# A change to a kernel

A Trainium2 kernel in raw Bass. Each change is traced through the code before it is run; then its result is given, and at the end why.

## The inputs

The reference program's inputs, by name, type and shape:

~~~text
L0_attn_a_inputs_q: float32 [8, 512, 256]
L0_attn_a_Wq: float32 [256, 256]
L0_attn_a_bq: float32 [256]
L0_attn_a_Wk: float32 [256, 256]
L0_attn_a_bk: float32 [256]
L0_attn_a_Wv: float32 [256, 256]
L0_attn_a_bv: float32 [256]
L0_attn_a_Wo: float32 [256, 256]
L0_attn_a_bo: float32 [256]
L0_attn_b_in_proj_w: float32 [1024, 256]
L0_attn_b_conv_w: float32 [512, 512, 4]
L0_attn_b_conv_b: float32 [512]
L0_attn_b_dt_w: float32 [512, 512]
L0_attn_b_dt_b: float32 [512]
L0_attn_b_A_log: float32 [512, 16]
L0_attn_b_D: float32 [512]
L0_attn_b_B_w: float32 [16, 512]
L0_attn_b_C_w: float32 [16, 512]
L0_attn_b_out_w: float32 [256, 512]
L0_ffn_Wr: float32 [256, 8]
L0_ffn_br: float32 [8]
L0_ffn_W1: float32 [8, 256, 512]
L0_ffn_b1: float32 [8, 512]
L0_ffn_W2: float32 [8, 512, 256]
L0_ffn_b2: float32 [8, 256]
~~~

## The kernel

This version passes the check below. Parts that the changes do not touch are left out, as marked.

~~~python
from contextlib import ExitStack
import concourse.bass as bass
from concourse import mybir
P = 128
BATCH, SEQ, D = 8, 512, 256
TOK = BATCH * SEQ
NCH = TOK // P
CPB = SEQ // P
KD = D // P
HEAD = 16
HPT = P // HEAD
E, HID = 8, 512
KH = HID // P
DI, NS, TAPS = 512, 16, 4
KI = DI // P
TILES = NCH + E - 1
TURNS = TILES // 2
XB = 8
XT = XB // 2
PAD = TAPS - 1
# ... lines 21 to 35 left out
Z_AT = (14, 18, 27, 30)
XT_AT = 1
U_AT = (3, 4, 7, 9)
TH_AT = (10, 11, 12, 13)
BCHI_AT = 14
ZTH_AT = (8, 10, 15)
GATE_AT = (8, 10, 15)
Z_BANK = (1, 1, 1, 0)
U_BANK = (0, 1, 0, 0)
POOL_C = (0, 2, 4, 6, 8, 10, 12, 14)
NPC, NVC = len(POOL_C), NS - len(POOL_C)
def pool_c(st):
    return sum(s < st for s in POOL_C)
AT_BANKS = ((6, 0, 3), (7, 3, 3), (1, 6, 2))
C_ID, C_TRI, C_ONE, C_BLK = 0, P, 2 * P, 3 * P
C_RST = 4 * P
C_THR = C_RST + E * NCH
C_DESC = C_THR + NCH
C_IOTA = C_DESC + E
C_STK = C_IOTA + 40
C_TOK = C_STK + 32
C_REG = C_TOK + NCH
C_ALL = C_REG + E
REGION = TOK + P
SPARE = TILES - NCH
# ... lines 61 to 67 stand in the diff
def build(nc, T):
    with ExitStack() as ctx:
        sems = {}
        def S(name):
            if name not in sems:
                sems[name] = ctx.enter_context(nc.semaphore(name))
            return sems[name]
        def sb(name, shape, dt=F32):
            return ctx.enter_context(nc.sbuf_tensor(name, shape, dt))
        x_all = sb("x", [P, NCH, XW])
        x = x_all[:, :, 0:D]
        mean, rstd, pmax = [x_all[:, :, i] for i in (X_MEAN, X_RSTD, X_PMAX)]
        cst = sb("cst", [P, C_ALL])
        stats = sb("stats", [P, NCH, 6])
        nw = [sb(f"nw{i}", [P, NCH]) for i in range(4)]
        ident = cst[:, C_ID:C_ID + P]
        tri, ones = cst[:, C_TRI:C_TRI + P], cst[:, C_ONE:C_ONE + P]
        blk = cst[:, C_BLK:C_BLK + P]
        heads = cst[:, C_BLK:C_BLK + P].rearrange("p (h m) -> p h m", h=HPT)[:, :, 0]
        tapw = sb("tapw", [P, TAPS, KD, DI])
        zw = sb("zw", [P, KD, DI])
        dtw = sb("dtw", [P, KI, DI])
        bcw = sb("bcw", [P, KI, 2 * NS])
        outw = sb("outw", [P, KI, D])
        a_neg = sb("a_neg", [P, KI, NS])
# ... lines 93 to 97 left out
        wr = sb("wr", [P, KD, E])
# ... lines 99 to 104 left out
        AR = 33800
        arena = sb("arena", [P, AR])
        class Space:
            def __init__(self, at):
                self.at = at
            def take(self, n):
                v = arena[:, self.at:self.at + n]
                self.at += n
                assert self.at <= AR, self.at
                return v
        fs = Space(0)
# ... lines 116 to 119 left out
        s = Space(FEED)
# ... lines 121 to 132 left out
        a_v = s.take(CPB * KD * (P + 1)).rearrange("p (c k n) -> p c k n", c=CPB, k=KD)
        a_kv = s.take(KD * (P + HPT)).rearrange("p (k n) -> p k n", k=KD)
        a_nr = s.take(CPB * KD * HPT)
        a_o = s.take(CPB * D).rearrange("p (c d) -> p c d", c=CPB)
        a_ot = s.take(KD * SEQ).rearrange("p (k t) -> p k t", k=KD)
        s = Space(4 * KD * HID)
        r_lg, r_eq, r_ex, r_oh, r_pm, r_tot, r_cum = [s.take(NCH * E) for _ in range(7)]
        r_mx, r_se, r_m2, r_pf = [s.take(NCH) for _ in range(4)]
        r_tl, r_te, r_w, r_run = [s.take(E) for _ in range(4)]
        r_te40 = s.take(40)
        r_cmp = r_lg
        r_cmp2 = arena[:, 4 * KD * HID:4 * KD * HID + 40 * E]
        assert s.at <= 6 * KD * HID
        s = Space(E * KD * HID + 6 * KH * D)
        f_xn = [s.take(2 * D).rearrange("p (c d) -> p c d", c=2) for _ in range(2)]
        s0 = Space(0)
        f_xn += [s0.take(2 * D).rearrange("p (c d) -> p c d", c=2) for _ in range(NXB - 2)]
        f_xt = [s.take(2 * D).rearrange("p (k t) -> p k t", k=KD) for _ in range(2)]
        LATE1, LATE2 = (0, 1, 4, 5), (6, 7)
        assert s.at == E * KD * HID + E * KH * D
        s = Space(FEED)
        pad = s.take(XW)
        t_x = [s.take(XW) for _ in range(XB)]
        t_n = [s.take(D) for _ in range(2)]
        t_xt = [s.take(KD * P).rearrange("p (k t) -> p k t", k=KD) for _ in range(2)]
# ... lines 158 to 166 stand in the diff
        m_w = s.take(KI * SEQ).rearrange("p (k t) -> p k t", k=KI)
        m_xn = s.take(CPB * D).rearrange("p (c d) -> p c d", c=CPB)
        m_xt = s.take(KD * (SEQ + PAD)).rearrange("p (k t) -> p k t", k=KD)
        m_a = [s.take(KI * SEQ).rearrange("p (k t) -> p k t", k=KI) for _ in range(2)]
        m_b = [s.take(KI * SEQ).rearrange("p (k t) -> p k t", k=KI) for _ in range(4)]
        m_q = s.take(KI * SEQ).rearrange("p (k t) -> p k t", k=KI)
        m_y = s.take(KI * SEQ).rearrange("p (k t) -> p k t", k=KI)
        m_c = [s.take(SEQ) for _ in range(2)]
        m_bc = [sb(f"m_bc{i}", [4 * NS, SEQ], F32R) for i in range(2)]
        ps = [ctx.enter_context(nc.psum_tensor(f"ps{i}", [P, 512], F32)) for i in range(8)]
        xs = [nc.dram_tensor(f"sorted_rows{r}", (E * REGION + SPARE * P, XW), F32, kind="Internal").ap() for r in range(2)]
        x_mid = nc.dram_tensor("residual", (TOK, D), F32, kind="Internal").ap()
        block = ctx.enter_context(nc.Block())
        def done(r, par):
            return r * (TURNS + 1 - par)
        def turn_bank(r, u):
            return TURN_BANKS[r][2 * u >= GROUPS[r][1][0]][u % 2]
        def row(c):
            return ds(c, 1) if not isinstance(c, int) else slice(c, c + 1)
        def load_w1(eng, r, e):
            eng.dma_start(w1[:, e], T["W1"][e].rearrange("(k p) h -> p k h", p=P)).then_inc(S(f"ld_ffn{r}"), 16)
        def load_w2(eng, r, e):
            eng.dma_start(w2[:, e], T["W2"][e].rearrange("(k p) d -> p k d", p=P)).then_inc(S(f"ld_ffn{r}"), 16)
        def load_ffn(eng, r):
            for e in range(E):
                if e not in LATE1:
                    load_w1(eng, r, e)
                if e not in LATE2:
                    load_w2(eng, r, e)
            eng.dma_start(b2, T["b2"].partition_broadcast(P)).then_inc(S(f"ld_ffn{r}"), 16)
        def load_late(eng, r):
            eng.wait_ge(S(f"f{r}_tab"), 1)
            for e in LATE1:
                load_w1(eng, r, e)
            for e in LATE2:
                load_w2(eng, r, e)
        LD_FFN = 16 * (2 * E + 1)
        @block.sync
        def _(sp):
            xin = T["x"].rearrange("b (c p) d -> p b c d", p=P)
            for b in range(BATCH):
                if b == 1:
# ... lines 209 to 221 stand in the diff
                                       min_val=0, max_val=E * REGION + (SPARE - 1) * P)
                    return xs[r][ds(r0, P)]
                load_late(sp, r)
                sp.wait_ge(S("pad"), 2 * r + 2)
                for e in range(E):
                    r0 = sp.value_load(end_row[0:1, e:e + 1], min_val=e * REGION, max_val=e * REGION + TOK)
                    sp.dma_start(xs[r][ds(r0, P)], pad).then_inc(S(f"f{r}_pad"), 16)
                sp.dma_start(xs[r][E * REGION:].rearrange("(n p) d -> p n d", p=P),
                             pad.unsqueeze(1).to_broadcast([P, SPARE, XW])).then_inc(S(f"f{r}_pad"), 16)
                def load(k, kmod, par):
                    if not (isinstance(k, int) and k < XT):
                        sp.wait_ge(S(f"f{r}_st{par}"), 16 * (k - XT + 1))
                    sp.dma_start(t_x[2 * kmod + par], at(2 * k + par)).then_inc(S(f"f_x{2 * kmod + par}"), 16)
                sp.wait_ge(S(f"f{r}_scat"), 16 * NCH)
                sp.wait_ge(S(f"f{r}_pad"), 16 * (E + 1))
                for k in range(XT):
                    load(k, k, 0)
                    load(k, k, 1)
                whole = TURNS // XT
                with sp.Fori(1, whole) as i:
                    for m in range(XT):
                        load(XT * i + m, m, 0)
                        load(XT * i + m, m, 1)
                for k in range(XT * whole, TURNS + 1):
                    load(k, k % XT, 0)
# ... lines 247 to 249 left out
            sp.wait_ge(S("f0_st0"), 16 * (TURNS + 1))
            sp.wait_ge(S("f0_st1"), 16 * TURNS)
            for b in range(BATCH):
                sp.dma_start(x[:, b * CPB:(b + 1) * CPB, :],
                             x_mid[b * SEQ:(b + 1) * SEQ].rearrange("(c p) d -> p c d", p=P))\
                    .then_inc(S(f"ld_mid{min(b, 1)}"), 16)
            sp.wait_ge(S("m_xupd"), 2 * BATCH)
            load_ffn(sp, 1)
            tiles_loop(1)
            sp.wait_ge(S("f1_st0"), 16 * (TURNS + 1))
            sp.wait_ge(S("f1_st1"), 16 * TURNS)
        @block.gpsimd
        def _(g):
# ... lines 263 to 271 left out
            def a_bias(b):
                g.wait_ge(S("a_xn"), b + 1)
                xv = x[:, ds(CPB * b, CPB) if not isinstance(b, int) else slice(CPB * b, CPB * b + CPB), :]
# ... lines 275 to 279 left out
            def scatter(r, g_):
                g.wait_ge(S(f"f{r}_pos"), g_ + 1)
                g.wait_ge(S("tok"), 1)
                for c in range(*GROUPS[r][g_]):
                    g.indirect_dma_start(out=xs[r], out_offset=bass.IndirectOffsetOnAxis(ap=pos[:, c:c + 1], axis=0),
                                         in_=x_all[:, c, :], in_offset=None).then_inc(S(f"f{r}_scat"), 16)
            def send_tiles(r):
                for j in range(TILES):
# ... lines 288 to 290 left out
                    g.indirect_dma_start(out=x_mid if r == 0 else T["out"].rearrange("b s d -> (b s) d"),
# ... lines 292 to 308 left out
                            g.wait_ge(S("m_cs"), NPC * b + pool_c(st) + 1)
                            g.tensor_tensor(m_b[st % 4], m_b[st % 4], m_c[pool_c(st) % 2].unsqueeze(1).to_broadcast([P, KI, SEQ]),
                                            ALU.mult).then_inc(S("m_cp"), 1)
                    g.wait_ge(S("m_c"), NVC * b + n + 2 - pool_c(n + 2))
                    g.wait_ge(S("m_cp"), NPC * b + pool_c(n + 2))
                    g.wait_ge(S("m_nsum"), (NS // 2) * b + p)
                    g.tensor_tensor(m_q, m_b[n % 4], m_b[(n + 1) % 4], ALU.add).then_inc(S("m_q"), 1)
            pairs(0)
            with g.Fori(1, BATCH) as b:
                pairs(b)
            scatter(1, 0)
            g.wait_ge(S("m_xupd"), 2 * BATCH)
            padding(1)
            scatter(1, 1)
            send_tiles(1)
        @block.scalar
        def _(a):
            a.dma_start(wqkv[:, :, 0:D], T["Wq"].rearrange("(k p) n -> p k n", p=P)).then_inc(S("ld_a"), 16)
            a.dma_start(wqkv[:, :, D:2 * D], T["Wk"].rearrange("(k p) n -> p k n", p=P)).then_inc(S("ld_a"), 16)
            a.dma_start(wqkv[:, :, 2 * D:3 * D], T["Wv"].rearrange("(k p) n -> p k n", p=P)).then_inc(S("ld_a"), 16)
            a.dma_start(wo, T["Wo"].rearrange("(k p) n -> p k n", p=P)).then_inc(S("ld_a"), 16)
            a.dma_start(bkv, T["bkv"].partition_broadcast(P)).then_inc(S("ld_a"), 16)
            a.dma_start(bo, T["bo"].partition_broadcast(P)).then_inc(S("ld_a"), 16)
            a.dma_start(bq, T["bq"]).then_inc(S("ld_a"), 16)
            a.dma_start(wr[:, :, :], T["Wr"].rearrange("(k p) e -> p k e", p=P)).then_inc(S("ld_r"), 16)
# ... lines 334 to 343 stand in the diff
                    a.wait_ge(S("a_kvp"), CPB * b)
                for k in range(KD):
                    last = a.activation(a_xt[:, k, :], ps[k][:, :], ACT.Copy)
                last.then_inc(S("a_xt"), 1)
            def attention(b, before, more):
                a.wait_ge(S("a_q"), b + 1)
                if not (isinstance(b, int) and b == 0):
                    a.wait_ge(S("a_qf"), b)
                for k in range(KD):
# ... lines 353 to 358 stand in the diff
                if not (isinstance(b, int) and b == 0):
                    a.wait_ge(S("a_kf"), b)
                a.activation(a_ek, a_k, ACT.Exp).then_inc(S("a_ek"), 1)
                if more:
                    xt_copy(b + 1)
            def o_copy(b):
                a.wait_ge(S("a_otr"), b + 1)
                if not (isinstance(b, int) and b == 0):
                    a.wait_ge(S("a_ymm"), b)
                for k in range(KD):
                    last = a.activation(a_ot[:, k, :], ps[2 + k][:, :], ACT.Copy)
                last.then_inc(S("a_ot"), 1)
            a.wait_ge(S("ld_a"), 16 * 7)
            xt_copy(0)
            attention(0, False, True)
            with a.Fori(1, BATCH - 1) as b:
                attention(b, True, True)
            attention(BATCH - 1, True, False)
            o_copy(BATCH - 1)
            def route_unit(r, u):
                a.wait_ge(S(f"f{r}_tr"), u + 1)
                if u >= 2:
                    a.wait_ge(S(f"f{r}_lgmm"), u - 1)
                a.activation(f_xt[u % 2], ps[turn_bank(r, u)][:, :].rearrange("p (k t) -> p k t", k=KD), ACT.Copy)\
                    .then_inc(S(f"f{r}_xt"), 1)
            def route_exp(r, g_):
# ... lines 385 to 404 stand in the diff
                    a.activation(mvec[:, 1, :], mvec[:, 1, :], ACT.Copy, scale=0.5).then_inc(S("m_aexp"), 1)
                else:
                    route_exp(1, 0)
                    for u in range(GROUPS[1][1][0] // 2, NCH // 2):
                        route_unit(1, u)
                    route_exp(1, 1)
                def xt(par, n):
                    a.wait_ge(S(f"f_tr{par}"), n + 1 + done(r, par))
                    a.wait_ge(S(f"f_h{par}"), n + done(r, par))
                    a.activation(t_xt[par], ps[par][:, 0:KD * P].rearrange("p (k t) -> p k t", k=KD), ACT.Copy)\
                        .then_inc(S(f"f_xt{par}"), 1)
                def relu(e, par, n):
                    a.wait_ge(S(f"f_ht{par}"), n + 1 + done(r, par))
                    a.wait_ge(S(f"f_ymm{par}"), n + done(r, par))
                    for k in range(KH):
                        last = a.activation(t_ht[par][:, k, :], ps[4 + par][:, k * P:(k + 1) * P], ACT.Relu,
                                            bias=b1t[:, row(e), k:k + 1].rearrange("p a b -> p (a b)"))
                    last.then_inc(S(f"f_relu{par}"), 1)
                def expert(j):
                    return a.value_load(tile_e[0:1, ds(j, 1)] if not isinstance(j, int) else tile_e[0:1, j:j + 1],
                                        min_val=0, max_val=E - 1)
                H = TILES // 2
                a.wait_ge(S(f"f{r}_tab"), 1)
                xt(0, 0)
# ... lines 429 to 441 left out
            def m_xtcopy(n):
                a.wait_ge(S("m_tr"), n + 1)
                a.wait_ge(S("m_zmm"), KI * n)
                for k in range(KD):
                    last = a.activation(m_xt[:, k, PAD:], ps[k][:, :], ACT.Copy)
                last.then_inc(S("m_xt"), 1)
            def m_uevac(n, par, o):
                a.wait_ge(S("m_umm"), KI * n + o + 1)
                if not (isinstance(n, int) and n < 2):
# ... lines 451 to 457 left out
            def m_bchi(n, par):
                a.wait_ge(S("m_bcmm"), n + 1)
                a.activation(m_bc[par][0:2 * NS, :], ps[0][0:2 * NS, :], ACT.Copy).then_inc(S("m_bchi"), 1)
# ... lines 461 to 463 left out
            def m_sigmoid(n, par):
                a.wait_ge(S("m_th"), KI * n + KI)
                a.activation(m_dt[par], m_dt[par], ACT.Copy, bias=0.5, scale=0.5).then_inc(S("m_dt0"), 1)
# ... lines 467 to 479 left out
            def m_scan(b, par, more):
                def decays(st):
                    n = NS * b + st
                    if not (isinstance(b, int) and n < 2):
# ... lines 484 to 489 left out
                for st in range(NS):
# ... lines 491 to 495 left out
                    a.activation(m_b[st % 4], m_b[st % 4], ACT.Copy, bias=1e-6).then_inc(S("m_eps"), 1)
                    if st in POOL_C:
                        a.wait_ge(S("m_cb"), n + 1)
                        i = pool_c(st)
                        if not (isinstance(b, int) and NPC * b + i < 2):
                            a.wait_ge(S("m_cp"), NPC * b + i - 1)
                        a.activation(m_c[i % 2], ps[3][:, :], ACT.Copy).then_inc(S("m_cs"), 1)
# ... lines 503 to 521 left out
        def _(v):
# ... lines 523 to 531 left out
            def layer_norm_scales(lo=0, hi=NCH):
                me, m2e, mo, m2o = [stats[:, lo:hi, i] for i in (1, 2, 4, 5)]
                d, q, var, t = [w[:, lo:hi] for w in nw]
# ... lines 535 to 537 left out
                v.tensor_scalar(mean[:, lo:hi], q, 0.5, None, ALU.mult)
# ... lines 539 to 541 left out
                y = rstd[:, lo:hi]
# ... lines 543 to 550 left out
            def first_stats(lo, hi):
                for c in range(lo, hi):
                    last = row_stats(c)
                link(last)
                layer_norm_scales(lo, hi)
            def a_norm(b):
                if not (isinstance(b, int) and b == 0):
# ... lines 558 to 561 left out
            def a_kvbias(b):
                if not (isinstance(b, int) and b == 0):
# ... lines 564 to 575 left out
            def a_normalise(b):
                v.wait_ge(S("a_at"), b + 1)
                if not (isinstance(b, int) and b == 0):
# ... lines 579 to 594 left out
            def a_qfeature(b):
                v.wait_ge(S("a_eq"), b + 1)
                if not (isinstance(b, int) and b == 0):
# ... lines 598 to 607 left out
            def a_update(b):
                v.wait_ge(S("a_ymm"), b + 1)
                v.wait_ge(S("a_bias"), b + 1)
                for h in range(2):
                    c = CPB * b + 2 * h
                    xv = x[:, ds(c, 2) if not isinstance(b, int) else slice(c, c + 2), :]
# ... lines 614 to 619 left out
            def attention(b, before, more):
                if more:
                    a_norm(b + 1)
                if before:
# ... lines 624 to 627 left out
                if before:
                    a_update(b - 1)
                a_mask(b)
            v.wait_ge(S("ld_x0"), 16)
            first_stats(0, CPB)
            a_norm(0)
            v.wait_ge(S("ld_x1"), 16 * (BATCH - 1))
            first_stats(CPB, NCH)
            v.wait_ge(S("ld_a"), 16 * 7)
            v.wait_ge(S("ld_cst"), 16)
            v.wait_ge(S("a_vone"), 1)
            attention(0, False, True)
            with v.Fori(1, BATCH - 1) as b:
                attention(b, True, True)
            attention(BATCH - 1, True, False)
            a_normalise(BATCH - 1)
            a_update(BATCH - 1)
            def route_unit(r, u):
                if u >= NXB:
                    v.wait_ge(S(f"f{r}_tr"), u - NXB + 1)
                for c in range(2):
                    last = ln_apply(f_xn[u % NXB][:, c, :], 2 * u + c)
                last.then_inc(S(f"f{r}_xn"), 1)
            def route_choose(r, g_):
                lo, hi = GROUPS[r][g_]
                n = hi - lo
                lg, eq, ex, oh = [q[:, 0:n * E].rearrange("p (c e) -> p c e", e=E) for q in (r_lg, r_eq, r_ex, r_oh)]
# ... lines 655 to 661 stand in the diff
                link(v.tensor_tensor(eq, lg, top, ALU.is_equal))
                v.tensor_tensor(lg, lg, top, ALU.subtract).then_inc(S(f"f{r}_lg"), 1)
                link(v.tensor_tensor(eq, eq, cst[:, C_DESC:C_DESC + E].unsqueeze(1).to_broadcast([P, n, E]), ALU.mult))
                link(v.tensor_reduce(m2, eq, AX.X, ALU.max))
                v.tensor_tensor(oh, eq, m2.unsqueeze(2).to_broadcast([P, n, E]), ALU.is_equal)\
                    .then_inc(S(f"f{r}_oh"), 1)
                v.wait_ge(S(f"f{r}_ex"), g_ + 1)
                link(v.tensor_reduce(se, ex, AX.X, ALU.add))
                link(v.reciprocal(mx, se))
                link(v.tensor_copy(pmax[:, lo:hi], mx))
            def route_place(r, g_):
                lo, hi = GROUPS[r][g_]
                n = hi - lo
                ce, ec = "p (c e) -> p c e", "p (e c) -> p e c"
                tot, cum = [q.rearrange(ec, e=E)[:, :, 0:n] for q in (r_tot, r_cum)]
                oh, pm = [q[:, 0:n * E].rearrange(ce, e=E) for q in (r_oh, r_pm)]
                starts = cst[:, C_REG:C_REG + E]
                run = r_run if g_ else starts
                link(v.memset(r_tot, 0.0))
                v.wait_ge(S(f"f{r}_rank"), g_ + 1)
                link(v.tensor_copy(tot, ps[RANK_BANK[g_]][:, NCH * E:NCH * E + n * E].rearrange("p (c e) -> p e c", e=E)))
                link(v.tensor_tensor_scan(out=r_cum, data0=cst[:, C_RST:C_RST + E * NCH], data1=r_tot, initial=0.0,
                                          op0=ALU.mult, op1=ALU.add))
                link(v.tensor_tensor(tot, cum, tot, ALU.subtract))
                link(v.tensor_tensor(tot, tot, run.unsqueeze(2).to_broadcast([P, E, n]), ALU.add))
                v.tensor_tensor(r_run.unsqueeze(2), run.unsqueeze(2), cum[:, :, n - 1:n], ALU.add)
                link(v.tensor_tensor(pm, ps[RANK_BANK[g_]][:, 0:n * E].rearrange(ce, e=E),
# ... lines 689 to 691 left out
                placed = v.tensor_copy(pos[:, lo:hi], r_pf[:, 0:n])
                placed.then_inc(S(f"f{r}_pos"), 1)
                if g_ == 0:
# ... lines 695 to 713 left out
            def feed(r, updated, n_updated):
# ... lines 715 to 728 left out
                def norm(k, n, kmod, par):
                    q = 2 * kmod + par
                    tx = t_x[q]
                    before = r * ((TILES - q + XB - 1) // XB)
                    v.wait_ge(S(f"f_x{q}"), 16 * (n + before + 1))
                    if not (isinstance(k, int) and k == 0):
# ... lines 735 to 737 left out
                def bias(k, par):
                    j = 2 * k + par
                    e = v.value_load(tile_e[0:1, ds(j, 1)] if not isinstance(j, int) else tile_e[0:1, j:j + 1],
                                     min_val=0, max_val=E - 1)
                    v.wait_ge(S(f"f_ymm{par}"), k + 1 + done(r, par))
                    if not (isinstance(k, int) and k == 0):
# ... lines 744 to 756 left out
                def turn(k, n, kmod):
# ... lines 758 to 760 left out
                    if not (isinstance(k, int) and k == TURNS - 1):
# ... lines 762 to 784 left out
            def m_norm(n):
                if not (isinstance(n, int) and n == 0):
# ... lines 787 to 809 left out
            def m_final(b, par):
                v.wait_ge(S("m_nsum"), (NS // 2) * (b + 1))
                v.wait_ge(S("m_sz"), KI * (b + 1))
                for k in range(KI):
                    last = v.scalar_tensor_tensor(out=m_y[:, k, :], in0=m_u[par][:, k, :], scalar=mvec[:, 2, k:k + 1],
                                                  in1=ps[4 + k][:, :], op0=ALU.mult, op1=ALU.add)
                last.then_inc(S("m_y0"), 1)
                v.wait_ge(S("m_y0"), b + 1)
                v.scalar_tensor_tensor(out=m_y, in0=m_y, scalar=0.5, in1=m_sz[par], op0=ALU.mult, op1=ALU.mult)\
                    .then_inc(S("m_y"), 1)
            def m_update(b, h):
                v.wait_ge(S("m_omm"), 2 * b + h + 1)
                c = CPB * b + 2 * h
                xv = x[:, ds(c, 2) if not isinstance(c, int) else slice(c, c + 2), :]
                bank = 0 if isinstance(b, int) and b == BATCH - 2 else h
# ... lines 825 to 832 left out
            def m_db(b, par, st):
# ... lines 834 to 837 left out
                elif not (isinstance(b, int) and b == 0):
# ... lines 839 to 841 left out
            def m_scan(b, par, before, more, clip):
# ... lines 843 to 861 left out
                def others(st):
# ... lines 863 to 866 left out
                    if before and st == 2:
                        m_final(b - 1, 1 - par)
                    if before and st == 5:
                        m_update(b - 1, 0)
                    if before and st == (6 if more else 7):
# ... lines 872 to 895 left out
                        m_db(b + 1, 1 - par, 0)
                    c_product(st + 1)
                    others(st + 1)
            def m_all(clip):
                m_scan(0, 0, False, True, clip)
                with v.Fori(0, (BATCH - 2) // 2) as i:
                    m_scan(2 * i + 1, 1, True, True, clip)
                    m_scan(2 * i + 2, 0, True, True, clip)
                m_scan(BATCH - 1, 1, True, False, clip)
            v.wait_ge(S("m_zero"), 3)
            v.wait_ge(S("ld_mid1"), 16 * (BATCH - 1))
            first_stats(CPB, NCH)
            m_gate(0, 0, 0)
            m_gate(0, 0, 1)
            m_dtw(0, 0)
            m_bclo(0, 0)
            m_gate(0, 0, 2)
            v.wait_ge(S("m_w"), 1)
            m_db(0, 0, 0)
            binds = v.value_load(far_flag[0:1, 0:1], min_val=0, max_val=P * KI * NS)
            links = count[0]
            with v.If(binds > 0):
                m_all(True)
            count[0] = links
# ... lines 920 to 927 stand in the diff
        @block.tensor
# ... lines 929 to 934 stand in the diff
                    t.wait_ge(S("a_xt"), b)
                for k in range(KD):
                    for c in range(CPB):
                        last = turned(ps[k][:, c * P:(c + 1) * P], a_xn[:, c, :], k, c)
                last.then_inc(S("a_tr"), 1)
            def a_query(b):
                t.wait_ge(S("a_xt"), b + 1)
                for m in range(KD):
                    for k in range(KD):
                        last = t.matmul(ps[2 + m][:, :], wqkv[:, k, m * P:(m + 1) * P], a_xt[:, k, :],
                                        start=(k == 0), stop=(k == KD - 1))
                last.then_inc(S("a_q"), 1)
            def a_keyvalue(b):
                for c in range(CPB):
                    if c >= 2:
                        t.wait_ge(S("a_kb"), CPB * b + c - 1)
                    for k in range(KD):
                        last = t.matmul(ps[4 + c % 2][:, :], a_xt[:, k, c * P:(c + 1) * P], wqkv[:, k, D:3 * D],
                                        start=(k == 0), stop=(k == KD - 1))
                    last.then_inc(S("a_kvp"), 1)
            def a_attend(b):
                t.wait_ge(S("a_qf"), b + 1)
                t.wait_ge(S("a_mask"), b + 1)
                if not (isinstance(b, int) and b == 0):
# ... lines 959 to 964 left out
                                        start=True, stop=True)
                last.then_inc(S("a_at"), 1)
            def a_kvmm(b):
                t.wait_ge(S("a_kf"), b + 1)
                for k in range(KD):
                    for c in range(CPB):
                        last = t.matmul(ps[4][:, k * (P + 1):(k + 1) * (P + 1)], a_k[:, c, k * P:(k + 1) * P],
                                        a_v[:, c, k, :], start=(c == 0), stop=(c == CPB - 1))
                last.then_inc(S("a_kvmm"), 1)
            def a_oturn(b, newest_q):
                t.wait_ge(S("a_o"), b + 1)
                t.wait_ge(S("a_eq"), newest_q + 1)
                for k in range(KD):
                    for c in range(CPB):
                        last = turned(ps[2 + k][:, c * P:(c + 1) * P], a_o[:, c, :], k, c)
                last.then_inc(S("a_otr"), 1)
            def a_out(b):
                t.wait_ge(S("a_ot"), b + 1)
                for c in range(CPB):
                    for k in range(KD):
                        last = t.matmul(ps[6 + c // 2][:, (c % 2) * D:(c % 2) * D + D], a_ot[:, k, c * P:(c + 1) * P],
                                        wo[:, k, :], start=(k == 0), stop=(k == KD - 1))
                last.then_inc(S("a_ymm"), 1)
            def attention(b, before, more):
# ... lines 989 to 1000 stand in the diff
            t.wait_ge(S("ld_a"), 16 * 7)
            t.wait_ge(S("a_vone"), 1)
            attention(0, False, True)
            with t.Fori(1, BATCH - 1) as b:
                attention(b, True, True)
            attention(BATCH - 1, True, False)
            a_attend(BATCH - 1)
            a_oturn(BATCH - 1, BATCH - 1)
            a_out(BATCH - 1)
            def route_turn(r, u):
                t.wait_ge(S(f"f{r}_xn"), u + 1)
                before = u if turn_bank(r, u) == turn_bank(r, max(u - 1, 0)) else u - 1
                if before > 0:
                    t.wait_ge(S(f"f{r}_xt"), before)
                bank = ps[turn_bank(r, u)]
                for k in range(KD):
                    for c in range(2):
                        last = turned(bank[:, (2 * k + c) * P:(2 * k + c + 1) * P], f_xn[u % NXB][:, c, :], k, c)
                last.then_inc(S(f"f{r}_tr"), 1)
            def route_logits(r, u):
                t.wait_ge(S(f"f{r}_xt"), u + 1)
                g_ = int(2 * u >= GROUPS[r][1][0])
# ... lines 1023 to 1029 stand in the diff
                for u in range(lo, hi):
                    route_turn(r, u)
                    if u > lo:
                        route_logits(r, u - 1)
                route_logits(r, hi - 1)
            def route_rank(r, g_):
                n = (GROUPS[r][g_][1] - GROUPS[r][g_][0]) * E
                t.wait_ge(S(f"f{r}_oh"), g_ + 1)
# ... lines 1038 to 1054 stand in the diff
                    t.wait_ge(S("a_xupd"), BATCH)
                    half = GROUPS[0][0][1] // 2
                    route_units(0, 0, half)
# ... lines 1058 to 1067 stand in the diff
                    route_units(1, GROUPS[1][1][0] // 2, NCH // 2)
                    route_rank(1, 1)
                def tr(par, n):
                    t.wait_ge(S(f"f_n{par}"), n + 1 + done(r, par))
                    if not (isinstance(n, int) and n == 0):
                        t.wait_ge(S(f"f_xt{par}"), n + done(r, par))
                    for k in range(KD):
                        last = turned(ps[par][:, k * P:(k + 1) * P], t_n[par], k, 0)
                    last.then_inc(S(f"f_tr{par}"), 1)
                def expert(j):
                    return t.value_load(tile_e[0:1, ds(j, 1)] if not isinstance(j, int) else tile_e[0:1, j:j + 1],
                                        min_val=0, max_val=E - 1)
                def first(j, par, n):
                    e = expert(j)
                    t.wait_ge(S(f"f_xt{par}"), n + 1 + done(r, par))
                    t.wait_ge(S(f"f_hc{par}"), n + done(r, par))
                    for k in range(KD):
                        last = t.matmul(ps[2 + par][:, :], t_xt[par][:, k, :],
                                        w1[:, row(e), k, :].rearrange("p a h -> p (a h)"),
                                        start=(k == 0), stop=(k == KD - 1))
                    last.then_inc(S(f"f_h{par}"), 1)
                def turn_hidden(par, n):
                    t.wait_ge(S(f"f_hc{par}"), n + 1 + done(r, par))
                    t.wait_ge(S(f"f_relu{par}"), n + done(r, par))
                    for k in range(KH):
# ... lines 1093 to 1133 left out
            def m_conv(n, o, h):
                if h == 0:
# ... lines 1136 to 1138 left out
                    if o == 2 and not (isinstance(n, int) and n < 2):
                        t.wait_ge(S("m_xupd"), 2 * (n - 2) + 1)
                for k in range(2 * h, 2 * h + 2):
                    for d in range(KD):
                        last = t.matmul(ps[U_BANK[o]][:, :], tapw[:, k, d, o * P:(o + 1) * P], m_xt[:, d, k:k + SEQ],
                                        start=(k == 0 and d == 0), stop=(k == TAPS - 1 and d == KD - 1))
                if h:
                    last.then_inc(S("m_umm"), 1)
            def m_dtmm(n, o):
# ... lines 1148 to 1152 left out
                for k in range(KI):
                    last = t.matmul(ps[o % 2][:, :], dtw[:, k, o * P:(o + 1) * P], m_u[m_par[0]][:, k, :],
                                    start=(k == 0), stop=(k == KI - 1))
                last.then_inc(S("m_dmm"), 1)
            def m_bcmm(n):
                t.wait_ge(S("m_th"), KI * n + 3)
                for k in range(KI):
                    last = t.matmul(ps[0][0:2 * NS, :], bcw[:, k, :], m_u[m_par[0]][:, k, :],
                                    start=(k == 0), stop=(k == KI - 1))
                last.then_inc(S("m_bcmm"), 1)
            def m_zmm(n, o):
                if o == 0:
                    t.wait_ge(S("m_u"), KI * n + 2)
                    if not (isinstance(n, int) and n < 2):
# ... lines 1167 to 1173 left out
                for k in range(KD):
                    last = t.matmul(ps[Z_BANK[o]][:, :], zw[:, k, o * P:(o + 1) * P], m_xt[:, k, PAD:],
                                    start=(k == 0), stop=(k == KD - 1))
                last.then_inc(S("m_zmm"), 1)
            def m_out(b, h, more):
                last_but_one = isinstance(b, int) and b == BATCH - 2
# ... lines 1180 to 1189 left out
                for c in (2 * h, 2 * h + 1):
                    for k in range(KI):
                        last = t.matmul(ps[0 if last_but_one else h][:, (c % 2) * D:(c % 2) * D + D], m_y[:, k, c * P:(c + 1) * P],
                                        outw[:, k, :], start=(k == 0), stop=(k == KI - 1))
# ... lines 1194 to 1223 left out
            def m_scan(b, par, before, more):
                m_par[0] = 1 - par
                for q in range(2 * NS):
# ... lines 1227 to 1229 left out
                    if q % 4 == 1:
                        if st + 2 < NS:
                            spread_b(b, par, st + 2)
                        spread_c(b, par, st + 1)
                        if q > 1:
                            m_nsum(b, q // 4 - 1)
                        elif before:
                            m_nsum(b - 1, NS // 2 - 1)
                    if q % 4 == 3 and st + 3 < NS:
                        spread_b(b, par, st + 3)
                    if more and q == 2 * NS - 2:
                        t.wait_ge(S("m_bclo"), b + 2)
                        spread_b(b + 1, 1 - par, 0)
                    out_at = OUT_AT if more else LAST_OUT_AT
                    if before and q in out_at:
                        m_out(b - 1, out_at.index(q), more)
                    if more:
                        m_pre(b + 1, q)
                    if more and q == 2 * NS - 1:
                        spread_b(b + 1, 1 - par, 1)
                    if not more and q % 2 == 0 and st2 in ROUTE_AT:
                        u = ROUTE_AT.index(st2)
                        if u == 0:
                            t.wait_ge(S("ld_r"), 16 * 3)
                            t.wait_ge(S("m_sz"), KI * BATCH)
                        if u:
                            route_logits(1, u - 1)
# ... lines 1257 to 1262 stand in the diff
            for q in range(2 * NS):
                m_pre(0, q)
            t.wait_ge(S("m_bclo"), 1)
            spread_b(0, 0, 0)
            spread_b(0, 0, 1)
            m_scan(0, 0, False, True)
            with t.Fori(0, (BATCH - 2) // 2) as i:
                m_scan(2 * i + 1, 1, True, True)
                m_scan(2 * i + 2, 0, True, True)
            m_scan(BATCH - 1, 1, True, False)
# ... lines 1273 to 1279 stand in the diff
def kernel(**inputs):
    import numpy as np
    import concourse.bacc as bacc
    from concourse import mybir as mb
    from concourse.bass_utils import run_bass_kernel_spmd as run
    def a(name):
        return np.asarray(inputs[name])
    def cols(v):
        return v.reshape(-1, P).T
    cst = np.zeros((P, C_ALL), np.float32)
    i = np.arange(P)
    cst[:, C_ID:C_ID + P] = i[:, None] == i
    cst[:, C_TRI:C_TRI + P] = i[:, None] <= i
    cst[:, C_ONE:C_ONE + P] = 1
    cst[:, C_BLK:C_BLK + P] = i[:, None] // HEAD == i // HEAD
    cst[:, C_RST:C_RST + E * NCH] = np.arange(E * NCH) % NCH != 0
    cst[:, C_THR:C_THR + NCH] = np.arange(NCH) * P
    cst[:, C_DESC:C_DESC + E] = E - np.arange(E)
    cst[:, C_IOTA:C_IOTA + 40] = np.arange(40)
    cst[:, C_TOK:C_TOK + NCH] = np.arange(NCH) * P + i[:, None]
    cst[:, C_REG:C_REG + E] = np.arange(E) * REGION - 1
    cst[:, C_STK:C_STK + 32] = i[:, None] % 32 == np.arange(32)
    B = "L0_attn_b_"
    arrays = {
        "cst": cst,
# ... lines 1305 to 1312 left out
        "ip_x": a(B + "in_proj_w")[0:DI],
        "zw": a(B + "in_proj_w")[DI:2 * DI].T,
        "conv": a(B + "conv_w").transpose(2, 1, 0),
        "dtw": a(B + "dt_w").T,
        "bcw": np.concatenate([a(B + "B_w"), a(B + "C_w")]).T,
        "outw": a(B + "out_w").T,
# ... lines 1319 to 1322 left out
    T, feed = {}, {}
    for name, v in arrays.items():
        v = np.ascontiguousarray(v)
        feed[f"in_{name}"] = v
        T[name] = nc.dram_tensor(f"in_{name}", v.shape, mb.dt.from_np(v.dtype), kind="ExternalInput").ap()
    T["out"] = nc.dram_tensor("out_x", (BATCH, SEQ, D), mb.dt.float32, kind="ExternalOutput").ap()
    build(nc, T)
    r = run(nc, [feed], core_ids=[0])
    return r.results[0]["out_x"]
~~~

## The check

Each version is built for the chip and then run in the instruction-level simulator with its race detector on. The run must end, and the outputs must be finite and agree with the reference within bounds. A version can fail by a data race, a semaphore race, a deadlock, NaN or inf, wrong values, a read of memory that it has not written, or a refusal by the build. The simulator fills memory that was never written with NaN and refuses most reads of bytes that still belong to an earlier tile. The race detector takes semaphore waits and drains, with what follows from them, as order. Queue order serves between TensorE's matmuls and transposes, except in the row-tile case below; on another engine it does not order a compute instruction's write after an earlier compute instruction's read, whatever the distance. It also counts as data races, when nothing orders them, two engines on one PSUM bank and 32-partition quadrant, reads included; two matmuls from different row tiles of one tiling mode into one bank and quadrant; and two Pool instructions in which different Q7 cores both read or both write the same 16 partitions, the cores being counted from each operand's start partition. A wait on an engine's compute instruction covers its earlier compute instructions. Most reads of SBUF or PSUM bytes last written under another tensor's name are refused, padding included.

## Change 1, to the kernel above

~~~diff
--- before.py
+++ after.py
@@ -61,7 +61,7 @@
 GROUPS = (((0, NCH // 2), (NCH // 2, NCH)), ((0, 22), (22, NCH)))
 ROUTE_AT = (1, 2, 3, 8, 9, 10, 11, 12, 13, 14, 15)
 TURN_BANKS = (((0, 2), (0, 2)), ((0, 0), (0, 2)))
-RANK_BANK = (1, 3)
+LOGIT_BANK, RANK_BANK = (1, 6), (3, 7)
 NXB = 6
 X_MEAN, X_RSTD, X_PMAX, X_TOK = D, D + 1, D + 2, D + 3
 XW = D + 4
@@ -158,9 +158,9 @@
         t_h = [s.take(HID) for _ in range(2)]
         t_ht = [s.take(HID).rearrange("p (k t) -> p k t", k=KH) for _ in range(2)]
         t_y = [s.take(D) for _ in range(2)]
-        s = Space(AR - KI * (DI + D))
-        cw = s.take(KI * DI).rearrange("p (k n) -> p k n", k=KI)
-        ipw = s.take(KI * D).rearrange("p (k n) -> p k n", k=KI)
+        cw = arena[:, AR - KI * DI:AR].rearrange("p (k n) -> p k n", k=KI)
+        tap_in = [dtw[:, :, :], tapw[:, 2:4].rearrange("p a b n -> p (a b) n"), dtw[:, :, :], cw]
+        ipw = outw[:, :, :]
         s = Space(0)
         m_u, m_dt, m_sz = [[s.take(KI * SEQ).rearrange("p (k t) -> p k t", k=KI) for _ in range(2)]
                            for _ in range(3)]
@@ -209,13 +209,17 @@
                     sp.dma_start(cst[:, :], T["cst"]).then_inc(S("ld_cst"), 16)
                 sp.dma_start(x[:, b * CPB:(b + 1) * CPB, :], xin[:, b]).then_inc(S(f"ld_x{min(b, 1)}"), 16)
             sp.wait_ge(S("ld_x1"), 16 * (BATCH - 1))
+            def load_tap(k):
+                sp.dma_start(tap_in[k], T["conv"][k].rearrange("(k p) d -> p k d", p=P)).then_inc(S("ld_cw"), 16)
+            sp.dma_start(ipw, T["ip_x"].rearrange("(k p) d -> p k d", p=P)).then_inc(S("ld_ipw"), 16)
+            load_tap(0)
+            load_tap(1)
             load_ffn(sp, 0)
+            sp.wait_ge(S("tap_mm"), KD)
+            load_tap(2)
+            sp.wait_ge(S("ld_cw"), 16 * 3)
             sp.wait_ge(S("a_xupd"), BATCH)
-            sp.dma_start(ipw, T["ip_x"].rearrange("(k p) d -> p k d", p=P)).then_inc(S("ld_ipw"), 16)
-            for k in range(TAPS):
-                if k:
-                    sp.wait_ge(S("tap_mm"), KD * k)
-                sp.dma_start(cw, T["conv"][k].rearrange("(k p) d -> p k d", p=P)).then_inc(S("ld_cw"), 16)
+            load_tap(3)
             def tiles_loop(r):
                 def at(j):
                     r0 = sp.value_load(tile_row[0:1, ds(j, 1)] if not isinstance(j, int) else tile_row[0:1, j:j + 1],
@@ -334,10 +338,14 @@
             a.dma_start(br[:, :], T["br"].partition_broadcast(P)).then_inc(S("ld_r"), 16)
             a.dma_start(b1t[:, :, :], T["b1"]).then_inc(S("ld_r"), 16)
             a.wait_ge(S("ld_x1"), 16 * (BATCH - 1))
-            for dst, name in ((zw, "zw"), (dtw, "dtw"), (bcw, "bcw"), (outw, "outw")):
+            for dst, name in ((zw, "zw"), (bcw, "bcw")):
                 a.dma_start(dst[:, :, :], T[name].rearrange("(k p) n -> p k n", p=P)).then_inc(S("ld_m"), 16)
             a.dma_start(a_neg[:, :, :], T["A_log"]).then_inc(S("ld_m"), 16)
             a.dma_start(mvec[:, :, :], T["mvec"]).then_inc(S("ld_m"), 16)
+            def tap(k):
+                for n in (KD * k, KD * k + 1):
+                    a.wait_ge(S("tap_mm"), n + 1)
+                    a.activation(tapw[:, k, n % KD, :], ps[(6 if k < 2 else 4) + n % 2][:, :], ACT.Copy).then_inc(S("tapw"), 1)
             def xt_copy(b):
                 a.wait_ge(S("a_tr"), b + 1)
                 if not (isinstance(b, int) and b == 0):
@@ -353,6 +361,9 @@
                     a.activation(a_eq[:, k, :], ps[2 + k][:, :], ACT.Exp, bias=bq[:, k:k + 1])
                     last = a.activation(a_rq[:, k, :], ps[2 + k][:, :], ACT.Relu, bias=bq[:, k:k + 1])
                 last.then_inc(S("a_eq"), 1)
+                if isinstance(b, int) and b == 0:
+                    tap(0)
+                    tap(1)
                 if before:
                     o_copy(b - 1)
                 a.wait_ge(S("a_kb"), CPB * b + CPB)
@@ -385,20 +396,17 @@
                 n = (GROUPS[r][g_][1] - GROUPS[r][g_][0]) * E
                 a.wait_ge(S(f"f{r}_lg"), g_ + 1)
                 a.activation(r_ex[:, 0:n], r_lg[:, 0:n], ACT.Exp).then_inc(S(f"f{r}_ex"), 1)
-            def tap(k):
-                for n in (KD * k, KD * k + 1):
-                    a.wait_ge(S("tap_mm"), n + 1)
-                    a.activation(tapw[:, k, n % KD, :], ps[4 + n % 2][:, :], ACT.Copy).then_inc(S("tapw"), 1)
             def feed(r):
                 if r == 0:
                     for u in range(NCH // 2):
                         route_unit(0, u)
                     route_exp(0, 0)
-                    tap(0)
+                    tap(2)
                     route_exp(0, 1)
-                    for k in range(1, TAPS):
-                        tap(k)
-                    a.wait_ge(S("ld_m"), 16 * 6)
+                    tap(3)
+                    for dst, name in ((dtw, "dtw"), (outw, "outw")):
+                        a.dma_start(dst[:, :, :], T[name].rearrange("(k p) n -> p k n", p=P)).then_inc(S("ld_m2"), 16)
+                    a.wait_ge(S("ld_m"), 16 * 4)
                     a.activation(a_neg[:, :, :], a_neg[:, :, :], ACT.Exp).then_inc(S("m_aexp"), 1)
                     a.wait_ge(S("m_aexp"), 1)
                     a.activation(a_neg[:, :, :], a_neg[:, :, :], ACT.Copy, scale=-1.0).then_inc(S("m_aexp"), 1)
@@ -655,7 +663,7 @@
                 mx, se, m2 = [q[:, 0:n] for q in (r_mx, r_se, r_m2)]
                 v.wait_ge(S("ld_r"), 16 * 3)
                 v.wait_ge(S(f"f{r}_lgmm"), hi // 2)
-                logits = ps[RANK_BANK[g_]][:, lo * E:hi * E].rearrange("p (c e) -> p c e", e=E)
+                logits = ps[LOGIT_BANK[g_]][:, lo * E:hi * E].rearrange("p (c e) -> p c e", e=E)
                 link(v.tensor_tensor(lg, logits, br[:, :].unsqueeze(1).to_broadcast([P, n, E]), ALU.add))
                 link(v.tensor_reduce(mx, lg, AX.X, ALU.max))
                 top = mx.unsqueeze(2).to_broadcast([P, n, E])
@@ -920,8 +928,8 @@
             with v.Else():
                 m_all(False)
             route_choose(1, 0)
+            m_final(BATCH - 1, 1)
             route_place(1, 0)
-            m_final(BATCH - 1, 1)
             m_update(BATCH - 1, 0)
             m_update(BATCH - 1, 1)
             feed(1, "m_stat", BATCH)
@@ -929,6 +937,17 @@
         def _(t):
             def turned(bank, src, k, n):
                 return t.transpose(bank, src[:, k * P:(k + 1) * P], ident)
+            def tap(k):
+                t.wait_ge(S("ld_ipw"), 16)
+                t.wait_ge(S("ld_cw"), 16 * max(k + 1, 2))
+                for d in range(KD):
+                    n = KD * k + d
+                    if n >= 2:
+                        t.wait_ge(S("tapw"), n - 1)
+                    for c in range(KI):
+                        last = t.matmul(ps[(6 if k < 2 else 4) + n % 2][:, :], ipw[:, c, d * P:(d + 1) * P], tap_in[k][:, c, :],
+                                        start=(c == 0), stop=(c == KI - 1))
+                    last.then_inc(S("tap_mm"), 1)
             def a_turn(b):
                 t.wait_ge(S("a_xn"), b + 1)
                 if not (isinstance(b, int) and b == 0):
@@ -989,12 +1008,17 @@
                 a_query(b)
                 if before:
                     a_attend(b - 1)
+                else:
+                    tap(0)
+                    tap(1)
                 a_keyvalue(b)
                 if before:
                     a_oturn(b - 1, b)
                     a_out(b - 1)
                 if more:
                     a_turn(b + 1)
+                if not before:
+                    t.wait_ge(S("tapw"), 2 * KD)
                 a_kvmm(b)
             t.wait_ge(S("ld_cst"), 16)
             a_turn(0)
@@ -1023,7 +1047,7 @@
                 for c in range(2):
                     j = (2 * u + c) * E
                     for k in range(KD):
-                        last = t.matmul(ps[RANK_BANK[g_]][:, j:j + E], f_xt[u % 2][:, k, c * P:(c + 1) * P], wr[:, k, :],
+                        last = t.matmul(ps[LOGIT_BANK[g_]][:, j:j + E], f_xt[u % 2][:, k, c * P:(c + 1) * P], wr[:, k, :],
                                         start=(k == 0), stop=(k == KD - 1))
                 last.then_inc(S(f"f{r}_lgmm"), 1)
             def route_units(r, lo, hi):
@@ -1038,17 +1062,6 @@
                 t.matmul(ps[RANK_BANK[g_]][:, 0:n], tri, r_oh[:, 0:n], start=True, stop=True)
                 t.matmul(ps[RANK_BANK[g_]][:, NCH * E:NCH * E + n], ones, r_oh[:, 0:n], start=True, stop=True)\
                     .then_inc(S(f"f{r}_rank"), 1)
-            def tap(k):
-                t.wait_ge(S("ld_ipw"), 16)
-                t.wait_ge(S("ld_cw"), 16 * (k + 1))
-                for d in range(KD):
-                    n = KD * k + d
-                    if n >= 2:
-                        t.wait_ge(S("tapw"), n - 1)
-                    for c in range(KI):
-                        last = t.matmul(ps[4 + n % 2][:, :], ipw[:, c, d * P:(d + 1) * P], cw[:, c, :],
-                                        start=(c == 0), stop=(c == KI - 1))
-                    last.then_inc(S("tap_mm"), 1)
             def feed(r):
                 t.wait_ge(S("ld_r"), 16 * 3)
                 if r == 0:
@@ -1058,10 +1071,9 @@
                     route_units(0, half, half + 4)
                     route_rank(0, 0)
                     route_units(0, half + 4, NCH // 2)
-                    tap(0)
+                    tap(2)
                     route_rank(0, 1)
-                    for k in range(1, TAPS):
-                        tap(k)
+                    tap(3)
                     t.wait_ge(S("tapw"), TAPS * KD)
                 else:
                     t.wait_ge(S("m_stat"), BATCH)
@@ -1257,6 +1269,7 @@
                         if ROUTE_AT[u - 1] + 1 < st2:
                             t.wait_ge(S("m_xupd"), 2 * b)
                         route_turn(1, u)
+            t.wait_ge(S("ld_m2"), 16 * 2)
             t.wait_ge(S("m_far"), 1)
             t.matmul(ps[7][:, 0:1], ones, far_sum[:, :], start=True, stop=True).then_inc(S("m_farsum"), 1)
             t.wait_ge(S("m_stack"), 1)
@@ -1273,7 +1286,6 @@
             route_logits(1, len(ROUTE_AT) - 1)
             route_rank(1, 0)
             m_nsum(BATCH - 1, NS // 2 - 1)
-            t.wait_ge(S("f1_pos"), 1)
             m_out(BATCH - 1, 0, False)
             m_out(BATCH - 1, 1, False)
             feed(1)
~~~

### Trace

1. Hunks in order.
 - Constants: `RANK_BANK = (1, 3)` becomes `LOGIT_BANK, RANK_BANK = (1, 6), (3, 7)`.
 - Arena: `cw` moves to the last KI*DI = 2048 columns; `tap_in` uses `dtw`, `tapw[:, 2:4]`, `dtw`, `cw`; `ipw` becomes `outw`.
 - SP: ipw and taps 0, 1 load early, tap 2 after `tap_mm` 2, tap 3 after `a_xupd`.
 - ACT: `ld_m` carries four loads; `tap` moves up; taps 0, 1 sit in attention(0), taps 2, 3 in feed(0); `dtw`/`outw` load late on `ld_m2`.
 - Vector: logits come from LOGIT_BANK; `m_final(BATCH - 1, 1)` precedes `route_place(1, 0)`.
 - PE: taps 0, 1 in attention(0) on banks 6/7, a `tapw` 4 wait, logits to LOGIT_BANK, taps 2, 3 in feed(0), a `ld_m2` wait, and the `f1_pos` wait removed.

2. Shapes of the borrowed buffers. `tapw` is [P, 4, 2, 512], so `tapw[:, 2:4]` merges to [P, 4, 512], matching conv[k] as [P, KI, DI]. `dtw` is [P, 4, 512]. `outw` is [P, 4, 256], matching ip_x. Each matmul has a 128-column stationary slice and 512 fp32 output columns, one 2 KiB bank. Loads and reads use the same tensor names (`dtw`, `tapw`, `outw`, `arena`), so no foreign-name read arises.

3. Can `ld_cw` be met by the wrong load? Loads 0 and 1 are in flight together, and PE waits `16 * max(k + 1, 2)` = 32 for both. The Trainium skill warns that two DMAs sharing a semaphore can fill each other's count; here only the complete 32 is used. Load 2 is issued after `tap_mm` >= 2, which itself follows PE's wait for 32. PE waits 48 for tap 2; load 3 is issued only after `sp.wait_ge(S("ld_cw"), 16 * 3)`. Every threshold is a full sum.

4. Overwrites. Load 2 overwrites `dtw`, read by tap 0, whose two groups give `tap_mm` 1 and 2: the wait is for KD = 2. ACT writes `tapw[:, 0]` and `tapw[:, 1]` in taps 0, 1, while tap 1 reads `tapw[:, 2:4]`: disjoint. ACT's first write to `tapw[:, 2]` waits for `tap_mm` >= 5, past tap 1's last group at 4. The final `dtw` and `outw` DMAs follow ACT's wait for `tap_mm` >= 8, after the last readers.

5. The tap PSUM chain. n = 0 bank 6, n = 1 bank 7, n = 2 bank 6 with `tapw` >= 1, n = 3 bank 7 with `tapw` >= 2: each waits for the copy out of its own bank. n = 4 and 5 use banks 4 and 5 with satisfied waits 3 and 4. n = 6 waits 5, the copy of n = 4; n = 7 waits 6. Banks 4/5 were attention's, but PE waits `a_xupd` BATCH first. ACT's formula `(6 if k < 2 else 4) + n % 2` agrees with PE's.

6. Do banks 6/7 collide in attention(0)? After the taps PE writes banks 4/5 (key/value), 0/1 (turn) and 4 (kvmm). Banks 6 and 7 return in `a_attend(0)` and `a_out(0)` during attention(1). The added `t.wait_ge(S("tapw"), 2 * KD)` stands before `a_kvmm(0)`, so all four ACT reads have ended.

7. Is there a cycle in attention(0)? PE signals `a_q`, then taps; at n = 2 it needs `tapw` 1. ACT finishes `a_eq`, runs `tap(0)`, `tap(1)`, and only then waits for `a_kb`, which needs PE's later key/value work. SP issues loads 0 and 1 after the x loads alone, before its own wait on `tap_mm`. No edge points back.

8. `cw` covers arena 31752 to 33800. Its load still follows `a_xupd` BATCH. Feed space from FEED: 260 + 2080 + 512 + 512 + 1024 + 1024 + 512 = 5924 columns; w1, w2 and b2 take about 8192 + 8192 + 2048, so it ends near 24356. Mamba space puts `m_y` at 30726..32774 and `m_c` to 33798, overlapping `cw`, but these results follow PE's tap 3 through the `tapw` and FFN chain. No new overlap in time is visible.

9. `ld_m`: zw, bcw, a_neg, mvec are four loads, and ACT waits 64. Lines not printed could hold another wait on it; none printed does. `dtw` and `outw` have PE readers `m_dtmm` and `m_out`; PE waits `ld_m2` 32 before the first `m_pre`.

10. Round 0 routing. Group 0 logits go to bank 1, read by Vector after `f0_lgmm` 8; meanwhile PE writes bank 6, then rank in bank 3. Group 1 rank goes to bank 7 while bank 6 is read. FFN's `first` writes bank 3 for par 1 and `tr` writes bank 1 only after `f_n1`, from Vector after placement. Attention's reads of 1, 3, 6, 7 precede `a_xupd`: ACT's bank 3 read feeds `a_ot`, then `a_ymm`.

11. Round 1, group 0. Rank has n = 176; columns 256..432 fit. Bank 3 last held the C spread. `route_rank` waits `f1_oh`, which Vector raises after all its C products; ACT's bank 3 read at st = 14 precedes the next spread into that bank, whose waits are not printed but whose code is unchanged.

12. Does removing `t.wait_ge(S("f1_pos"), 1)` expose anything? It had protected rank data in bank 1 from `m_out(BATCH - 1, 1)`. Rank now sits in bank 3, while `m_out` writes 0 and 1. Bank 1 still holds logits, read in `route_choose(1, 0)`; `m_out` consumes `m_y` from `m_final`, later on Vector, so a wait on `m_y` 8 covers that read. The wait line itself is unprinted, but data demands it, and Vector's link waits stand between. Bank 0's turn data was drained, since `route_logits` waits `f1_xt`.

13. Does the new Vector order deadlock? `route_choose` raises `f1_oh` and needs ACT's exp. PE runs `route_rank`, then `m_nsum(7, 7)`, raising `m_nsum` to 64. `m_final` needs 64 and not `f1_pos`. Vector then places with `f1_rank` already signalled, while PE's `m_out` runs freely. Pool reaches `scatter(1, 0)` after all pairs, so `m_q` is not held up.

14. SBUF under that order: `m_final` reads `m_u[1]` at 2048..4096 and `m_sz[1]` at 10240..12288; the r_ buffers lie at 4096..6144, over `m_dt[0]`. Disjoint. Group 1 of round 1 writes banks 6 and 7 after `m_stat` 8, past `m_final`'s reads of 4..7.

15. Weighing: no printed line leaves an access unordered or a count unmet. The riskiest access is `m_out` into bank 1 without the `f1_pos` wait, closed by moving rank to bank 3 and `m_final` after `route_choose`. Next is the `dtw` reuse, closed by `tap_mm` KD. The residual risk is an unprinted wait on `ld_m` or `m_y`. The forecast is a pass.

Verdict before the run: it passes the check (chance of passing: 85 in 100).

### Result

The version passed the check.

## Why change 1 passed

A near version failed with a semaphore race:

~~~text
SemaphoreRace: PE (I-8278) waits for semaphore $104 ld_cw >= 16, which can be met by SP (I-63) (incremented it to 16) and also by SP (I-64) (incremented it to 32): on hardware the wait may pass after either.
~~~

From that version to this one:

~~~diff
--- before.py
+++ after.py
@@ -218,4 +218,5 @@
             sp.wait_ge(S("tap_mm"), KD)
             load_tap(2)
+            sp.wait_ge(S("ld_cw"), 16 * 3)
             sp.wait_ge(S("a_xupd"), BATCH)
             load_tap(3)
@@ -939,5 +940,5 @@
             def tap(k):
                 t.wait_ge(S("ld_ipw"), 16)
-                t.wait_ge(S("ld_cw"), 16 * (k + 1))
+                t.wait_ge(S("ld_cw"), 16 * max(k + 1, 2))
                 for d in range(KD):
                     n = KD * k + d
~~~

The weak place is `ld_cw`, counted by four SP loads. In the kernel before, each load after the first followed `sp.wait_ge(S("tap_mm"), KD * k)`, so PE's `16 * (k + 1)` always met a finished load. The change issues `load_tap(0)` and `load_tap(1)` back to back, so both can be in flight.

The near version kept `16 * (k + 1)`. Its message has PE waiting for `ld_cw >= 16` with I-63 and I-64 both able to satisfy it; these are likely the two loads, and the wait likely the one in `tap(0)`. Here `16 * max(k + 1, 2)` asks for 32, the sum of both loads.

The second differing line, `sp.wait_ge(S("ld_cw"), 16 * 3)`, keeps load 3 from being issued while load 2 is in flight. `a_xupd` does not order it, so PE's wait for 48 would be open in the same way (not run alone).

The deciding rule is in the message and in the Trainium skill's page on DMA: two DMAs in flight on one semaphore can fill a threshold before the first has landed. On a chip, tap 0 could then read a partly loaded `dtw` (not run).

The trace in hindsight. The forecast was right. Step 3 decided it: it tests the thresholds 32, 48 and the SP wait, which are the lines that differ from the near version. Step 15 calls `m_out` into bank 1 the riskiest access; the near run shows a fault at `ld_cw`, already closed in step 3.

Step 10 is false in "Group 1 rank goes to bank 7 while bank 6 is read": `route_rank` waits for `f0_oh` 2, which Vector raises after reading those logits.

Steps 9, 11, 12 and 14 lean partly on left-out lines: other waits on `ld_m`, the spread's waits, the wait on `m_y`, and where `m_stat` is raised. The pass settles these doubts for the simulator.

To carry over. When a change lets loads that were serialised by their consumer overlap on one semaphore, check that each wait asks for the full sum of the loads it needs and of any that may be in flight with them, and that every further load is ordered after those increments or after the wait.
